# Weight preparation moved to the host: the transpose block is replaced by casting DMAs inside the ffn block

A Trainium2 kernel in raw Bass for eight cores, reviewed for correctness before it was run.

## The reference

~~~python
import numpy as np
import jax
import jax.numpy as jnp
def _softmax(x, axis=-1):
    return jax.nn.softmax(x, axis=axis)
def _gelu(x):
    return jax.nn.gelu(x, approximate=True)
def _silu(x):
    return jax.nn.silu(x)
def _sigmoid(x):
    return jax.nn.sigmoid(x)
def _layernorm(x, axis=-1, eps=1e-5):
    m = jnp.mean(x, axis=axis, keepdims=True)
    v = jnp.var(x, axis=axis, keepdims=True)
    return (x - m) / jnp.sqrt(v + eps)
def _scatter_add(tgt, idx, src, axis=0):
    return tgt.at[idx].add(src)
def _segment_sum(src, seg, n):
    return jax.ops.segment_sum(src, seg, n)
kernel_name = 'mk_recurrent_d1_jaxref_1024_c9a68d'
def setup_inputs(seed: int = 0):
    np.random.seed(seed)
    _w = jnp.asarray
    def _L0_attn_setup():
        import jax, jax.numpy as jnp
        import numpy as np
        B, L, E, H, G, W, D = (2, 4096, 1024, 16, 2, 256, 64)
        def _rope(q, k, sin, cos):
            qe, qo = (q[..., ::2], q[..., 1::2])
            ke, ko = (k[..., ::2], k[..., 1::2])
            q_rot = jnp.concatenate([qe * cos - qo * sin, qe * sin + qo * cos], axis=-1)
            k_rot = jnp.concatenate([ke * cos - ko * sin, ke * sin + ko * cos], axis=-1)
            return (q_rot, k_rot)
        key = jax.random.key(seed)
        ks = jax.random.split(key, 8)
        kv_dim = E // (H // G)
        s = 0.02
        return {'x': jax.random.normal(ks[0], (B, L, E), jnp.float32), 'Wq1': jax.random.normal(ks[1], (E, E), jnp.float32) * s, 'Wq2': jax.random.normal(ks[2], (E, E), jnp.float32) * s, 'Wk1': jax.random.normal(ks[3], (E, kv_dim), jnp.float32) * s, 'Wk2': jax.random.normal(ks[4], (E, kv_dim), jnp.float32) * s, 'Wv': jax.random.normal(ks[5], (E, kv_dim), jnp.float32) * s, 'Wout': jax.random.normal(ks[6], (E, E), jnp.float32) * s, 'bout': jnp.zeros((E,), jnp.float32), 'lq1': jnp.full((D,), 0.1, jnp.float32), 'lk1': jnp.full((D,), 0.1, jnp.float32), 'lq2': jnp.full((D,), -0.1, jnp.float32), 'lk2': jnp.full((D,), -0.1, jnp.float32)}
    _L0_attn_in = _L0_attn_setup()
    def _L0_ffn_setup():
        import jax, jax.numpy as jnp
        import numpy as np
        DIM = 1024
        HIDDEN = 3072
        SCALE = 1.0 / 127.0
        def _dequant(w_int, dtype):
            return w_int.astype(dtype) * jnp.asarray(SCALE, dtype)
        key = jax.random.key(seed)
        k_x, k_g, k_u, k_d = jax.random.split(key, 4)
        x = jax.random.normal(k_x, (4, 2048, DIM), dtype=jnp.float32)
        w_gate = jax.random.randint(k_g, (HIDDEN, DIM), -127, 128, dtype=jnp.int32)
        w_up = jax.random.randint(k_u, (HIDDEN, DIM), -127, 128, dtype=jnp.int32)
        w_down = jax.random.randint(k_d, (DIM, HIDDEN), -127, 128, dtype=jnp.int32)
        return {'x': x, 'w_gate': w_gate, 'w_up': w_up, 'w_down': w_down}
    _L0_ffn_in = _L0_ffn_setup()
    _d = {
        "L0_attn_x": _L0_attn_in["x"],
        "L0_attn_Wq1": _L0_attn_in["Wq1"],
        "L0_attn_Wq2": _L0_attn_in["Wq2"],
        "L0_attn_Wk1": _L0_attn_in["Wk1"],
        "L0_attn_Wk2": _L0_attn_in["Wk2"],
        "L0_attn_Wv": _L0_attn_in["Wv"],
        "L0_attn_Wout": _L0_attn_in["Wout"],
        "L0_attn_bout": _L0_attn_in["bout"],
        "L0_attn_lq1": _L0_attn_in["lq1"],
        "L0_attn_lk1": _L0_attn_in["lk1"],
        "L0_attn_lq2": _L0_attn_in["lq2"],
        "L0_attn_lk2": _L0_attn_in["lk2"],
        "L0_ffn_w_gate": _L0_ffn_in["w_gate"],
        "L0_ffn_w_up": _L0_ffn_in["w_up"],
        "L0_ffn_w_down": _L0_ffn_in["w_down"],
    }
    _x0 = _d["L0_attn_x"]
    _d["L0_attn_x"] = jax.random.normal(jax.random.fold_in(jax.random.key(seed), 1), (2, 16384, 1024), dtype=_x0.dtype)
    del _x0
    return _d
def reference(L0_attn_x, L0_attn_Wq1, L0_attn_Wq2, L0_attn_Wk1, L0_attn_Wk2, L0_attn_Wv, L0_attn_Wout, L0_attn_bout, L0_attn_lq1, L0_attn_lk1, L0_attn_lq2, L0_attn_lk2, L0_ffn_w_gate, L0_ffn_w_up, L0_ffn_w_down):
    def _L0_attn_ref(x, Wq1, Wq2, Wk1, Wk2, Wv, Wout, bout, lq1, lk1, lq2, lk2):
        import jax, jax.numpy as jnp
        import numpy as np
        B, L, E, H, G, W, D = (2, 4096, 1024, 16, 2, 256, 64)
        def _rope(q, k, sin, cos):
            qe, qo = (q[..., ::2], q[..., 1::2])
            ke, ko = (k[..., ::2], k[..., 1::2])
            q_rot = jnp.concatenate([qe * cos - qo * sin, qe * sin + qo * cos], axis=-1)
            k_rot = jnp.concatenate([ke * cos - ko * sin, ke * sin + ko * cos], axis=-1)
            return (q_rot, k_rot)
        Bx, Lx, _ = x.shape
        lambda_init = 0.8
        q1 = (x @ Wq1).reshape(Bx, Lx, H, D).transpose(0, 2, 1, 3)
        q2 = (x @ Wq2).reshape(Bx, Lx, H, D).transpose(0, 2, 1, 3)
        k1 = (x @ Wk1).reshape(Bx, Lx, G, D).transpose(0, 2, 1, 3)
        k2 = (x @ Wk2).reshape(Bx, Lx, G, D).transpose(0, 2, 1, 3)
        v = (x @ Wv).reshape(Bx, Lx, G, D).transpose(0, 2, 1, 3)
        pos = jnp.arange(Lx, dtype=jnp.float32)[:, None]
        div = jnp.exp(jnp.arange(0, D, 2, dtype=jnp.float32) * (-np.log(10000.0) / D))
        sin = jnp.sin(pos * div)[None, None]
        cos = jnp.cos(pos * div)[None, None]
        q1, k1 = _rope(q1, k1, sin, cos)
        q2, k2 = _rope(q2, k2, sin, cos)
        lam = jnp.clip(jnp.exp(lq1 @ lk1) - jnp.exp(lq2 @ lk2) + lambda_init, 0.1, 0.9)
        gidx = jnp.arange(H) % G
        k1h, k2h, vh = (k1[:, gidx], k2[:, gidx], v[:, gidx])
        nw = (Lx - W) // (W // 2) + 1
        idx = jnp.arange(nw)[:, None] * (W // 2) + jnp.arange(W)[None, :]
        def win(t):
            return t[:, :, idx, :]
        scale = 1.0 / np.sqrt(D)
        def attn(qw, kw, vw):
            sc = jnp.einsum('bhnqd,bhnkd->bhnqk', qw, kw) * scale
            p = jax.nn.softmax(sc, axis=-1)
            return jnp.einsum('bhnqk,bhnkd->bhnqd', p, vw)
        a1 = attn(win(q1), win(k1h), win(vh))
        a2 = attn(win(q2), win(k2h), win(vh))
        a = a1 - lam * a2
        a = a.reshape(Bx, H, nw * W, D).transpose(0, 2, 1, 3).reshape(Bx, nw * W, E)
        a = a[:, :Lx]
        return a @ Wout + bout
    def _L0_ffn_ref(x, w_gate, w_up, w_down):
        import jax, jax.numpy as jnp
        import numpy as np
        DIM = 1024
        HIDDEN = 3072
        SCALE = 1.0 / 127.0
        def _dequant(w_int, dtype):
            return w_int.astype(dtype) * jnp.asarray(SCALE, dtype)
        wg = _dequant(w_gate, x.dtype)
        wu = _dequant(w_up, x.dtype)
        wd = _dequant(w_down, x.dtype)
        gate = jnp.einsum('bsd,hd->bsh', x, wg)
        up = jnp.einsum('bsd,hd->bsh', x, wu)
        h = jax.nn.silu(gate) * up
        return jnp.einsum('bsh,dh->bsd', h, wd)
    x = L0_attn_x
    xn = _layernorm(x, axis=-1)
    s = _L0_attn_ref(xn, L0_attn_Wq1, L0_attn_Wq2, L0_attn_Wk1, L0_attn_Wk2, L0_attn_Wv, L0_attn_Wout, L0_attn_bout, L0_attn_lq1, L0_attn_lk1, L0_attn_lq2, L0_attn_lk2)
    g = _silu(_L0_ffn_ref(xn, L0_ffn_w_gate, L0_ffn_w_up, L0_ffn_w_down))
    x = x + s * g
    return x
~~~

## The kernel before

This version passed the check below.

Parts that the change does not touch are left out, as marked.

~~~python
import numpy as np
from contextlib import ExitStack
import concourse.bass as bass
import concourse.mybir as mybir
from concourse.bass_utils import run_bass_kernel_spmd
F32 = mybir.dt.float32
BF16 = mybir.dt.bfloat16
I32 = mybir.dt.int32
AF = mybir.ActivationFunctionType
ALU = mybir.AluOpType
AX = mybir.AxisListType
B, L, E, H, G, W, D = 2, 16384, 1024, 16, 2, 256, 64
HID = 3072
NCORE = 8
QPC = 4096
NW = 16
AW = 2176
ACH = AW // 128
PCH = QPC // 128
NCH = PCH + ACH
TGRP = 512
NGRP = QPC // TGRP
CPG = TGRP // 128
U_SHIFT = 12.0
EPS = 1e-5
INV127 = 1.0 / 127.0
INV127SQ = 1.0 / (127.0 * 127.0)
TT_SPLITS = [(0, 512), (512, 512), (1024, 512), (1536, 512), (2048, 128)]
def _rope_tables():
    dpos = np.arange(0, D, 2, dtype=np.float64)
    inv = np.exp(dpos * (-np.log(10000.0) / D))
    pa = np.zeros((64, 64), np.float32)
    pb = np.zeros((64, 64), np.float32)
    for dp in range(32):
        pa[dp, 2 * dp] = 1.0
        pa[32 + dp, 2 * dp + 1] = 1.0
        pb[dp, 2 * dp + 1] = -1.0
        pb[32 + dp, 2 * dp] = 1.0
    z = np.zeros_like(pa)
    pa128 = np.block([[pa, z], [z, pa]])
    pb128 = np.block([[pb, z], [z, pb]])
    paT = np.ascontiguousarray(pa128.T)
    pbT = np.ascontiguousarray(pb128.T)
    freqs128 = np.concatenate([inv, inv, inv, inv])
    return paT, pbT, freqs128
_PAT, _PBT, _FREQS128 = _rope_tables()
def _core_tables(qq):
    a0 = 2048 * qq
    pos = (a0 + np.arange(AW, dtype=np.float64))[None, :]
    ang = _FREQS128[:, None] * pos
    return np.cos(ang).astype(np.float32), np.sin(ang).astype(np.float32)
def build_nc():
    nc = bass.Bass("TRN2", target_bir_lowering=False)
    ap = lambda name, shape, dt, kind: nc.dram_tensor(name, shape, dt, kind=kind).ap()
    x_attn = ap("x_attn", [AW, E], F32, "ExternalInput")
    x_ffn = ap("x_ffn", [QPC, E], F32, "ExternalInput")
    wq1 = ap("wq1", [E, E], F32, "ExternalInput")
    wq2 = ap("wq2", [E, E], F32, "ExternalInput")
    wk1 = ap("wk1", [E, 128], F32, "ExternalInput")
    wk2 = ap("wk2", [E, 128], F32, "ExternalInput")
    wv = ap("wv", [E, 128], F32, "ExternalInput")
    wout = ap("wout", [E, E], F32, "ExternalInput")
    bout = ap("bout", [1, E], F32, "ExternalInput")
    lvec = ap("lvec", [1, 256], F32, "ExternalInput")
    wg_i = ap("wg_i", [HID, E], I32, "ExternalInput")
    wu_i = ap("wu_i", [HID, E], I32, "ExternalInput")
    wd_i = ap("wd_i", [E, HID], I32, "ExternalInput")
    tcos = ap("tcos", [128, AW], F32, "ExternalInput")
    tsin = ap("tsin", [128, AW], F32, "ExternalInput")
    paT = ap("paT", [128, 128], F32, "ExternalInput")
    pbT = ap("pbT", [128, 128], F32, "ExternalInput")
    iden = ap("iden", [128, 128], F32, "ExternalInput")
    out = ap("out", [QPC, E], F32, "ExternalOutput")
    scr_gu = ap("scr_gu", [24 * 128, 2048], BF16, "Internal")
    scr_g = ap("scr_g", [QPC, E], F32, "Internal")
    with ExitStack() as ctx:
        sb = lambda n, s, d: ctx.enter_context(nc.sbuf_tensor(n, s, d))
        mksem = lambda n: ctx.enter_context(nc.semaphore(n))
        ab_scale = sb("ab_scale", [128, NCH], F32)
        ab_bias = sb("ab_bias", [128, NCH], F32)
        ident_sb = sb("ident_sb", [128, 128], BF16)
        ubias = sb("ubias", [128, 1], F32)
        zbias = sb("zbias", [128, 1], F32)
        epsb = sb("epsb", [128, 1], F32)
        ones1 = sb("ones1", [1, 128], F32)
        s_const = mksem("s_const")
        s_iden = mksem("s_iden")
        s_wl = [mksem(f"s_wl{i}") for i in range(3)]
        s_tp = mksem("s_tp")
        s_tev = mksem("s_tev")
        s_tes = mksem("s_tes")
        s_ws = [mksem(f"s_ws{i}") for i in range(2)]
        c01 = ctx.enter_context(ExitStack())
        wdT_sb = c01.enter_context(nc.sbuf_tensor("wdT_sb", [128, 24 * E], BF16))
        wdT_sb3 = wdT_sb[:].rearrange("p (a b) -> p a b", b=E)
        with ExitStack() as c0:
            wrow = [c0.enter_context(nc.sbuf_tensor(f"wrow{i}", [128, HID], BF16)) for i in range(3)]
            stag = [c0.enter_context(nc.sbuf_tensor(f"stag{i}", [128, 8, 128], BF16)) for i in range(2)]
            pstr = [c0.enter_context(nc.psum_tensor(f"pstr{i}", [128, 128], BF16)) for i in range(6)]
            NPI = 56
            nk_of = lambda pi: 8 if pi < 48 else 24
            t0_of = lambda pi: 8 * pi if pi <= 48 else 384 + 24 * (pi - 48)
            def w_src(pi):
                if pi < 24:
                    return wg_i[pi * 128:(pi + 1) * 128, :]
                if pi < 48:
                    return wu_i[(pi - 24) * 128:(pi - 23) * 128, :]
                return wd_i[(pi - 48) * 128:(pi - 47) * 128, :]
            def w_dst(pi, k):
                if pi < 48:
                    return stag[pi % 2][:, k, :]
                return wdT_sb3[:, k, (pi - 48) * 128:(pi - 47) * 128]
            with nc.Block("prep") as blk:
                @blk.gpsimd
                def _(e):
                    e.dma_start(out=ident_sb[:], in_=iden).then_inc(s_iden, 16)
                    for pi in range(NPI):
                        if pi >= 3:
                            e.wait_ge(s_tp, t0_of(pi - 2))
                        e.dma_start(out=wrow[pi % 3][:, 0:128 * nk_of(pi)],
                                    in_=w_src(pi)).then_inc(s_wl[pi % 3], 16)
                @blk.tensor
                def _(e):
                    e.wait_ge(s_iden, 16)
                    for pi in range(NPI):
                        e.wait_ge(s_wl[pi % 3], 16 * (pi // 3 + 1))
                        for k in range(nk_of(pi)):
                            t = t0_of(pi) + k
                            if t >= 6:
                                e.wait_ge(s_tev if t % 2 == 0 else s_tes, (t - 6) // 2 + 1)
                            e.transpose(pstr[t % 6][:], wrow[pi % 3][:, k * 128:(k + 1) * 128],
                                        ident_sb[:]).then_inc(s_tp, 1)
                @blk.vector
                def _(e):
                    e.memset(ubias[:], -U_SHIFT)
                    e.memset(zbias[:], 0.0)
                    e.memset(epsb[:], EPS)
                    e.memset(ones1[:], 1.0).then_inc(s_const, 1)
                    for pi in range(NPI):
                        for k in range(0, nk_of(pi), 2):
                            t = t0_of(pi) + k
                            e.wait_ge(s_tp, t + 1)
                            if k == 0 and 2 <= pi < 48:
                                e.wait_ge(s_ws[pi % 2], 16 * (pi // 2))
                            e.tensor_copy(w_dst(pi, k), pstr[t % 6][:]).then_inc(s_tev, 1)
                @blk.scalar
                def _(e):
                    e.wait_ge(s_const, 1)
                    for pi in range(NPI):
                        for k in range(1, nk_of(pi), 2):
                            t = t0_of(pi) + k
                            e.wait_ge(s_tp, t + 1)
                            if k == 1 and 2 <= pi < 48:
                                e.wait_ge(s_ws[pi % 2], 16 * (pi // 2))
                            e.activation(w_dst(pi, k), pstr[t % 6][:], AF.Identity,
                                         bias=zbias[:], scale=1.0).then_inc(s_tes, 1)
                @blk.sync
                def _(e):
                    for pi in range(48):
                        e.wait_ge(s_tev, t0_of(pi + 1) // 2)
                        e.wait_ge(s_tes, t0_of(pi + 1) // 2)
                        c0_ = 0 if pi < 24 else 1024
                        r0_ = (pi % 24) * 128
                        e.dma_start(out=scr_gu[r0_:r0_ + 128, c0_:c0_ + 1024],
                                    in_=stag[pi % 2][:]).then_inc(s_ws[pi % 2], 16)
        s_x = [mksem(f"s_x{i}") for i in range(2)]
        s_st = mksem("s_st")
        s_mv = mksem("s_mv")
        s_ln = mksem("s_ln")
        s_rs = mksem("s_rs")
        s_nm = mksem("s_nm")
        s_bi = mksem("s_bi")
        s_xe = mksem("s_xe")
        s_xt = mksem("s_xt")
        s_xv = mksem("s_xv")
        s_w = [mksem(f"s_w{i}") for i in range(2)]
        s_gu = mksem("s_gu")
# ... lines 178 to 182 left out
        NM = 24 * NGRP
        with ExitStack() as c1:
            sb1 = lambda n, s, d: c1.enter_context(nc.sbuf_tensor(n, s, d))
            ps1 = lambda n, s, d: c1.enter_context(nc.psum_tensor(n, s, d))
# ... lines 187 to 190 left out
            tmpc = sb1("tmpc", [128, 2], F32)
            xn_tm = sb1("xn_tm", [128, CPG, E], BF16)
            xn_fm = [sb1(f"xn_fm{i}", [128, 8, TGRP], BF16) for i in range(2)]
            wgut = [sb1(f"wgut{i}", [128, 16, 128], BF16) for i in range(2)]
            silu_g = [sb1(f"silu_g{i}", [128, TGRP], BF16) for i in range(2)]
            h_sb = sb1("h_sb", [128, 24, TGRP], BF16)
            g_stage = [sb1(f"g_stage{i}", [128, E], F32) for i in range(2)]
            ps_xt = [ps1(f"ps_xt{i}", [128, 128], BF16) for i in range(2)]
            ps_gu = [ps1(f"ps_gu{i}", [128, TGRP], F32) for i in range(4)]
            ps_dn = [ps1(f"ps_dn{i}", [128, TGRP], F32) for i in range(2)]
            dn_pair = lambda tt: (ps_dn[0], ps_dn[1]) if tt % 2 == 0 else (ps_gu[0], ps_gu[1])
            with nc.Block("ffn") as blk:
                @blk.sync
                def _(e):
                    e.wait_ge(s_ws[0], 16 * 24)
                    e.wait_ge(s_ws[1], 16 * 24)
                    def load_chunk(ch):
                        if ch >= 2:
                            e.wait_ge(s_xe, ch - 1)
                        e.dma_start(out=xc1[ch % 2][:],
                                    in_=x_ffn[ch * 128:(ch + 1) * 128, :]).then_inc(s_x[ch % 2], 16)
                    for cc in range(CPG):
                        load_chunk(cc)
                    for grp in range(NGRP):
                        for m in range(24):
                            if grp + 1 < NGRP and m % 2 == 0 and m < 8:
                                load_chunk((grp + 1) * CPG + m // 2)
                            i = grp * 24 + m
                            if i >= 2:
                                e.wait_ge(s_gu, i - 1)
                            e.dma_start(out=wgut[m % 2][:],
                                        in_=scr_gu[m * 128:(m + 1) * 128, :]).then_inc(s_w[m % 2], 16)
                @blk.tensor
                def _(e):
                    def transposes(grp, t2):
                        for t in (t2, t2 + 1):
                            cc, k = divmod(t, 8)
                            g = grp * 32 + t
                            if k == 0:
                                e.wait_ge(s_xe, grp * CPG + cc + 1)
                            if g >= 2:
                                e.wait_ge(s_xv, g - 1)
                            e.transpose(ps_xt[g % 2][:], xn_tm[:, cc, k * 128:(k + 1) * 128],
                                        ident_sb[:]).then_inc(s_xt, 1)
                    for t2 in range(0, 32, 2):
                        transposes(0, t2)
                    for grp in range(NGRP):
                        fm = xn_fm[grp % 2]
                        for m in range(24):
                            if grp + 1 < NGRP and m >= 8:
                                transposes(grp + 1, (m - 8) * 2)
                            i = grp * 24 + m
                            par = m % 2
                            wt = wgut[par]
                            e.wait_ge(s_w[par], 16 * (i // 2 + 1))
                            if m == 0:
                                e.wait_ge(s_xv, 32 * (grp + 1))
                            if i >= 2:
                                e.wait_ge(s_sg, i - 1)
                                e.wait_ge(s_h, i - 1)
                            if m <= 1 and grp > 0:
                                e.wait_ge(s_g, 4 * grp)
                            for k in range(8):
                                e.matmul(ps_gu[par][:], wt[:, k, :], fm[:, k, :],
                                         start=(k == 0), stop=(k == 7))
                            for k in range(7):
                                e.matmul(ps_gu[2 + par][:], wt[:, 8 + k, :], fm[:, k, :],
                                         start=(k == 0), stop=False)
                            e.matmul(ps_gu[2 + par][:], wt[:, 15, :], fm[:, 7, :],
                                     start=False, stop=True).then_inc(s_gu, 1)
                        for tt in range(CPG):
                            pair = dn_pair(tt)
                            if tt >= 2:
                                e.wait_ge(s_g, grp * 4 + tt - 1)
                            elif tt == 0:
                                if grp > 0:
                                    e.wait_ge(s_g, grp * 4 - 1)
                                e.wait_ge(s_h, (grp + 1) * 24)
                            else:
                                e.wait_ge(s_sg, (grp + 1) * 24)
                            for k in range(24):
                                e.matmul(pair[0][:], h_sb[:, k, tt * 128:(tt + 1) * 128],
                                         wdT_sb3[:, k, 0:512], start=(k == 0), stop=(k == 23))
                            for k in range(23):
                                e.matmul(pair[1][:], h_sb[:, k, tt * 128:(tt + 1) * 128],
                                         wdT_sb3[:, k, 512:1024], start=(k == 0), stop=False)
                            e.matmul(pair[1][:], h_sb[:, 23, tt * 128:(tt + 1) * 128],
                                     wdT_sb3[:, 23, 512:1024], start=False,
                                     stop=True).then_inc(s_dn, 1)
                @blk.vector
                def _(e):
                    def stats(ch):
# ... lines 283 to 291 left out
                        e.tensor_tensor(tmpc[:, par:par + 1], mvb[:, par, 0:1],
                                        ab_scale[:, ch:ch + 1], ALU.mult).then_inc(s_nm, 1)
                        e.wait_ge(s_nm, ch + 1)
                        e.tensor_scalar(ab_bias[:, ch:ch + 1], tmpc[:, par:par + 1],
                                        -1.0, None, ALU.mult).then_inc(s_bi, 1)
                    def evac(grp, t2):
                        for t in (t2, t2 + 1):
                            cc, k = divmod(t, 8)
                            g = grp * 32 + t
                            e.wait_ge(s_xt, g + 1)
                            e.tensor_copy(xn_fm[grp % 2][:, k, cc * 128:(cc + 1) * 128],
                                          ps_xt[g % 2][:]).then_inc(s_xv, 1)
                    for cc in range(CPG):
                        stats(cc)
                    for t2 in range(0, 32, 2):
                        evac(0, t2)
                    for grp in range(NGRP):
                        for m in range(24):
                            if grp + 1 < NGRP:
                                if m % 2 == 0 and m < 8:
                                    stats((grp + 1) * CPG + m // 2)
                                if m >= 8:
                                    evac(grp + 1, (m - 8) * 2)
                            e.wait_ge(s_sg, grp * 24 + m + 1)
                            e.tensor_tensor(h_sb[:, m, :], ps_gu[2 + m % 2][:], silu_g[m % 2][:],
                                            ALU.mult).then_inc(s_h, 1)
                @blk.scalar
                def _(e):
                    def normalise(ch):
                        par = ch % 2
                        e.wait_ge(s_mv, ch + 1)
                        e.activation(lnc[:, par:par + 1], mvb[:, par, 1:2], AF.Ln,
                                     bias=epsb[:], scale=1.0).then_inc(s_ln, 1)
                        e.wait_ge(s_ln, ch + 1)
                        e.activation(ab_scale[:, ch:ch + 1], lnc[:, par:par + 1], AF.Exp,
                                     bias=zbias[:], scale=-0.5).then_inc(s_rs, 1)
                        e.wait_ge(s_x[par], 16 * (ch // 2 + 1))
                        e.wait_ge(s_bi, ch + 1)
                        if ch >= 4:
                            e.wait_ge(s_xv, (ch - 3) * 8)
                        e.activation(xn_tm[:, ch % CPG, :], xc1[par][:], AF.Identity,
                                     bias=ab_bias[:, ch:ch + 1],
                                     scale=ab_scale[:, ch:ch + 1]).then_inc(s_xe, 1)
                    for cc in range(CPG):
                        normalise(cc)
                    for grp in range(NGRP):
                        for m in range(24):
                            if grp + 1 < NGRP and m % 2 == 0 and m < 8:
                                normalise((grp + 1) * CPG + m // 2)
                            i = grp * 24 + m
                            e.wait_ge(s_gu, i + 1)
                            if i >= 2:
                                e.wait_ge(s_h, i - 1)
                            e.activation(silu_g[m % 2][:], ps_gu[m % 2][:], AF.Silu,
                                         bias=zbias[:], scale=INV127).then_inc(s_sg, 1)
                        for tt in range(CPG):
                            j = grp * 4 + tt
# ... lines 349 to 352 left out
                            e.activation(g_stage[tt % 2][:, 0:512], pair[0][:], AF.Silu,
                                         bias=zbias[:], scale=INV127SQ)
                            e.activation(g_stage[tt % 2][:, 512:1024], pair[1][:], AF.Silu,
                                         bias=zbias[:], scale=INV127SQ).then_inc(s_g, 1)
                            e.wait_ge(s_g, j + 1)
                            e.dma_start(out=scr_g[j * 128:(j + 1) * 128, :],
# ... lines 359 to 406 left out
        NHH = NW * H
        NT = 8 * ACH
        with ExitStack() as c2:
            sb2 = lambda n, s, d: c2.enter_context(nc.sbuf_tensor(n, s, d))
# ... lines 411 to 417 left out
            with ExitStack() as cp:
                sbp = lambda n, s, d: cp.enter_context(nc.sbuf_tensor(n, s, d))
                psp = lambda n, s, d: cp.enter_context(nc.psum_tensor(n, s, d))
# ... lines 421 to 457 left out
                NROPE = len(jobs)
                for tb, tn in TT_SPLITS:
                    jobs.append((wv_sb, 0, tb, tn, None))
                with nc.Block("proj") as blk:
                    @blk.gpsimd
                    def _(e):
                        e.wait_ge(s_gw, 16 * PCH)
# ... lines 465 to 472 left out
                        for it in range(NROPE):
                            tn = jobs[it][3]
                            e.wait_ge(s_rv, it + 1)
                            e.tensor_tensor(jobs[it][4], rt1[:, 0:tn], rt2[:, 0:tn],
                                            ALU.add).then_inc(s_rq, 1)
                    @blk.sync
                    def _(e):
                        e.wait_ge(s_gw, 16 * PCH)
                        e.dma_start(out=lv_sb[:], in_=lvec).then_inc(s_lv, 16)
                        for i in range(ACH):
                            if i >= 4:
                                e.wait_ge(s_axe, i - 3)
                            e.dma_start(out=xa_f32[i % 4][:],
                                        in_=x_attn[i * 128:(i + 1) * 128, :]).then_inc(s_xa[i % 4], 16)
                    @blk.tensor
                    def _(e):
                        e.wait_ge(s_lr, 1)
                        e.matmul(ps_lam[:], ones1[:], dots[:, 128:130],
                                 start=True, stop=True).then_inc(s_lb, 1)
                        for i in range(ACH):
                            e.wait_ge(s_axe, i + 1)
                            for k in range(8):
                                t = i * 8 + k
                                if t >= 2:
                                    e.wait_ge(s_axv if t % 2 == 0 else s_axs, t // 2)
                                e.transpose(ps_vt[t % 2][:], xa_tm[:, i % 4, k * 128:(k + 1) * 128],
                                            ident_sb[:]).then_inc(s_axt, 1)
                        e.wait_ge(s_pw, 16 * 9)
                        e.wait_ge(s_axv, NT // 2)
                        e.wait_ge(s_axs, NT // 2)
                        nvt = 0
                        for it, (w_t, m, tb, tn, dst) in enumerate(jobs):
# ... lines 505 to 513 left out
                            if dst is not None:
# ... lines 515 to 518 left out
                                e.matmul(ps_rb[:, 0:tn], pbT_sb[:], qf[:, it % 2, 0:tn],
                                         start=True, stop=True).then_inc(s_rp, 1)
                            else:
                                for jj in range(tn // 128):
                                    if nvt >= 2:
                                        e.wait_ge(s_vv, nvt - 1)
                                    e.transpose(ps_vt[nvt % 2][:], qf[:, it % 2, jj * 128:(jj + 1) * 128],
                                                ident_sb[:]).then_inc(s_vt, 1)
                                    nvt += 1
                    @blk.vector
                    def _(e):
                        e.memset(v0_tm[:], 0.0)
# ... lines 531 to 573 left out
                        for it, (w_t, m, tb, tn, dst) in enumerate(jobs):
                            if dst is not None:
# ... lines 576 to 580 left out
                                e.tensor_tensor(rt2[:, 0:tn], ps_rb[:, 0:tn],
                                                sin_sb[:, tb:tb + tn], ALU.mult).then_inc(s_rv, 1)
                            else:
                                for jj in range(tn // 128):
                                    e.wait_ge(s_vt, nvt + 1)
# ... lines 586 to 590 left out
                                    nvt += 1
                    @blk.scalar
                    def _(e):
                        e.wait_ge(s_lb, 1)
                        e.activation(lamt[:, 2:4], ps_lam[:], AF.Exp,
                                     bias=zbias[:], scale=1.0).then_inc(s_le, 1)
                        for i in range(ACH):
                            par, ch = i % 2, PCH + i
                            e.wait_ge(s_amv, i + 1)
                            e.activation(lnc2[:, par:par + 1], mvb2[:, par, 1:2], AF.Ln,
                                         bias=epsb[:], scale=1.0).then_inc(s_aln, 1)
                            e.wait_ge(s_aln, i + 1)
                            e.activation(ab_scale[:, ch:ch + 1], lnc2[:, par:par + 1], AF.Exp,
                                         bias=zbias[:], scale=-0.5).then_inc(s_ars, 1)
                            e.wait_ge(s_xa[i % 4], 16 * (i // 4 + 1))
                            e.wait_ge(s_abi, i + 1)
                            if i >= 4:
                                e.wait_ge(s_axt, (i - 3) * 8)
                            e.activation(xa_tm[:, i % 4, :], xa_f32[i % 4][:], AF.Identity,
                                         bias=ab_bias[:, ch:ch + 1],
                                         scale=ab_scale[:, ch:ch + 1]).then_inc(s_axe, 1)
                            for k in range(1, 8, 2):
                                t = i * 8 + k
                                e.wait_ge(s_axt, t + 1)
                                e.activation(xna_fm[:, k, i * 128:(i + 1) * 128], ps_vt[t % 2][:],
                                             AF.Identity, bias=zbias[:], scale=1.0).then_inc(s_axs, 1)
                        for it, (w_t, m, tb, tn, dst) in enumerate(jobs):
                            e.wait_ge(s_pj, it + 1)
                            if it >= 2:
                                if it - 2 < NROPE:
                                    e.wait_ge(s_rp, it - 1)
                                else:
                                    e.wait_ge(s_vt, 4 * (it - 1 - NROPE))
                            e.activation(qf[:, it % 2, 0:tn], ps_p[it % 2][:, 0:tn], AF.Identity,
                                         bias=zbias[:], scale=1.0).then_inc(s_qf, 1)
            with ExitStack() as cw:
                sbw = lambda n, s, d: cw.enter_context(nc.sbuf_tensor(n, s, d))
                psw = lambda n, s, d: cw.enter_context(nc.psum_tensor(n, s, d))
# ... lines 629 to 647 left out
                SH = [(0, 0), (0, 1), (1, 0), (1, 1)]
                tail_slot = lambda j: min((j // 4) * 16 + 18 + j % 4, NHH + 2 + j % 4)
                def tails_in(slot):
                    if slot < NHH + 2:
                        return [j for j in range(4 * NW) if tail_slot(j) == slot]
                    return [4 * NW - 4, 4 * NW - 3, 4 * NW - 2, 4 * NW - 1]
                rows256 = lambda t, n: t[n * 256:(n + 1) * 256, :].rearrange("(a p) e -> p a e", p=128)
                with nc.Block("attn") as blk:
                    @blk.sync
                    def _(e):
                        e.dma_start(out=bout_sb[:], in_=bout).then_inc(s_bo, 16)
# ... lines 659 to 667 left out
                        e.wait_ge(s_out[1], 16 * NW // 2)
                    @blk.gpsimd
                    def _(e):
                        e.dma_start(out=wout_sb[:],
                                    in_=wout.rearrange("(k p) n -> p k n", p=128)).then_inc(s_wo, 16)
                        for j in range(4 * NW):
# ... lines 674 to 681 left out
                            e.tensor_tensor(o_stage[par][:, s, half * 512:(half + 1) * 512], prod[:],
                                            x_win[par][:, s, half * 512:(half + 1) * 512],
                                            ALU.add).then_inc(s_os, 1)
                    @blk.tensor
                    def _(e):
                        def scores(hh):
                            n, h = divmod(hh, H)
                            hp, c, po = hh % 2, h // 2, (h % 2) * 64
                            for p in range(2):
                                qb, kb = (q1r, k1r) if p == 0 else (q2r, k2r)
                                if hh >= 2:
                                    e.wait_ge(s_p, 2 * (hh - 2) + p + 1)
# ... lines 694 to 700 left out
                        def values(hh):
                            n, h = divmod(hh, H)
                            hp, g = hh % 2, h % 2
                            vb = v0_tm if g == 0 else v1_tm
                            mhi = 65 if g == 0 else 128
                            e.wait_ge(s_p, 2 * hh + 2)
                            if hh >= 1:
# ... lines 708 to 716 left out
                        def spread(hh):
                            h = hh % H
                            hp, rp = hh % 2, (hh // 2) % 2
                            zp = 64 if h % 2 == 0 else 0
                            e.wait_ge(s_rz, hh + 1)
                            if hh == 0:
# ... lines 723 to 727 left out
                        def project_out(j):
# ... lines 729 to 736 left out
                            if j >= 1:
                                e.wait_ge(s_pr, j)
                            e.matmul(ps_w[:], ones1[:], bout_sb[:, half * 512:(half + 1) * 512],
                                     start=True, stop=False)
                            for k in range(7):
# ... lines 742 to 747 left out
                        for slot in range(NHH + 3):
# ... lines 749 to 754 left out
                            for j in tails_in(slot):
                                project_out(j)
                    @blk.vector
                    def _(e):
                        def evict(hh):
# ... lines 760 to 764 left out
                        def combine(hh):
# ... lines 766 to 769 left out
                            if hh == 0:
                                e.wait_ge(s_lbf, 1)
                            if h == 0 and n >= 2:
                                e.wait_ge(s_ow, 4 * (n - 1))
                            e.tensor_tensor(tcmb[hp][po:po + 64, 0:256], asb_e[hp][po:po + 64, 0:256],
# ... lines 775 to 798 left out
                        for slot in range(NHH + 3):
# ... lines 800 to 803 left out
                            for j in tails_in(slot):
                                gate(j)
                    @blk.scalar
                    def _(e):
                        def fetch_g(n):
                            e.dma_start(out=g_tm[n % 2][:], in_=rows256(scr_g, n)).then_inc(s_gr[n % 2], 16)
                        def exps(hh):
                            hp = hh % 2
                            for p in range(2):
                                e.wait_ge(s_s, 2 * hh + p + 1)
                                if hh >= 2 and p == 0:
                                    e.wait_ge(s_av, hh - 1)
                                e.activation(pe_sb[p][:, hp, :], ps_s[hp][p][:], AF.Exp,
                                             bias=ubias[:], scale=0.125).then_inc(s_p, 1)
                        def recips(hh):
                            rp = (hh // 2) % 2
                            zp = 64 if hh % 2 == 0 else 0
                            e.wait_ge(s_av, hh + 1)
                            if hh >= 4:
                                e.wait_ge(s_bc, hh - 3)
                            e.activation(rz32_sb[zp:zp + 1, rp, :], ps_a[zp:zp + 1, :], AF.Ln,
                                         bias=zbias[zp:zp + 1, :], scale=1.0).then_inc(s_zl, 1)
                            e.wait_ge(s_zl, hh + 1)
                            e.activation(rz_sb[zp:zp + 1, rp, :], rz32_sb[zp:zp + 1, rp, :], AF.Exp,
                                         bias=zbias[zp:zp + 1, :], scale=-1.0).then_inc(s_rz, 1)
                        e.wait_ge(s_gw, 16 * PCH)
                        fetch_g(0)
                        fetch_g(1)
                        for slot in range(NHH + 3):
# ... lines 833 to 836 left out
                            for j in tails_in(slot):
                                if j % 4 == 3 and j // 4 + 2 < NW:
                                    e.wait_ge(s_pr, j + 1)
                                    fetch_g(j // 4 + 2)
    return nc
_BUILD_CACHE = {}
def _get_nc():
    if "nc" not in _BUILD_CACHE:
        _BUILD_CACHE["nc"] = build_nc()
    return _BUILD_CACHE["nc"]
def make_in_maps(x, wq1, wq2, wk1, wk2, wv_, wout_, bout_, lvec, wg, wu, wd):
    iden = np.eye(128, dtype=np.float32)
    in_maps = []
    for core in range(NCORE):
        b, qq = core // 4, core % 4
        cos, sin = _core_tables(qq)
        in_maps.append(dict(
            x_attn=np.ascontiguousarray(x[b, 2048 * qq:2048 * qq + AW, :]),
            x_ffn=np.ascontiguousarray(x[b, 4096 * qq:4096 * (qq + 1), :]),
            wq1=wq1, wq2=wq2, wk1=wk1, wk2=wk2, wv=wv_, wout=wout_, bout=bout_,
            lvec=lvec, wg_i=wg, wu_i=wu, wd_i=wd,
            tcos=cos, tsin=sin, paT=_PAT, pbT=_PBT, iden=iden,
        ))
    return in_maps
def kernel(L0_attn_x, L0_attn_Wq1, L0_attn_Wq2, L0_attn_Wk1, L0_attn_Wk2,
           L0_attn_Wv, L0_attn_Wout, L0_attn_bout, L0_attn_lq1, L0_attn_lk1,
           L0_attn_lq2, L0_attn_lk2, L0_ffn_w_gate, L0_ffn_w_up, L0_ffn_w_down):
    x = np.ascontiguousarray(np.asarray(L0_attn_x, dtype=np.float32))
    f32 = lambda a: np.ascontiguousarray(np.asarray(a, dtype=np.float32))
    i32 = lambda a: np.ascontiguousarray(np.asarray(a, dtype=np.int32))
    lvec = np.concatenate([f32(L0_attn_lq1).ravel(), f32(L0_attn_lk1).ravel(),
                           f32(L0_attn_lq2).ravel(), f32(L0_attn_lk2).ravel()]).reshape(1, 256)
    nc = _get_nc()
    in_maps = make_in_maps(x, f32(L0_attn_Wq1), f32(L0_attn_Wq2), f32(L0_attn_Wk1),
                           f32(L0_attn_Wk2), f32(L0_attn_Wv), f32(L0_attn_Wout),
                           f32(L0_attn_bout).reshape(1, E), lvec,
                           i32(L0_ffn_w_gate), i32(L0_ffn_w_up), i32(L0_ffn_w_down))
    res = run_bass_kernel_spmd(nc, in_maps, core_ids=list(range(NCORE)))
    outp = np.empty((B, L, E), dtype=np.float32)
    for core in range(NCORE):
        b, qq = core // 4, core % 4
        outp[b, 4096 * qq:4096 * (qq + 1), :] = res.results[core]["out"]
    return outp
~~~

## The change

The on-chip prep phase, which transposed the int32 gate, up and down weights through the tensor engine, is removed. The host now lays the weights out in the order the matmuls read them. The Pool queue only casts int32 to bf16, gate and up into the DRAM scratch `scr_gu` and down straight into `wdT_sb`. These DMAs are issued inside the ffn block, so they overlap with the layernorm and the first group's matmuls. Eight `s_cv` semaphores and one `s_wd` semaphore tell the consumers when the data is there.

~~~diff
--- before.py
+++ after.py
@@ -61,11 +61,10 @@
     wv = ap("wv", [E, 128], F32, "ExternalInput")
     wout = ap("wout", [E, E], F32, "ExternalInput")
     bout = ap("bout", [1, E], F32, "ExternalInput")
     lvec = ap("lvec", [1, 256], F32, "ExternalInput")
-    wg_i = ap("wg_i", [HID, E], I32, "ExternalInput")
-    wu_i = ap("wu_i", [HID, E], I32, "ExternalInput")
-    wd_i = ap("wd_i", [E, HID], I32, "ExternalInput")
+    wgu_i = ap("wgu_i", [24 * 128, 2048], I32, "ExternalInput")
+    wd_i = ap("wd_i", [HID, E], I32, "ExternalInput")
     tcos = ap("tcos", [128, AW], F32, "ExternalInput")
     tsin = ap("tsin", [128, AW], F32, "ExternalInput")
     paT = ap("paT", [128, 128], F32, "ExternalInput")
     pbT = ap("pbT", [128, 128], F32, "ExternalInput")
@@ -84,86 +83,13 @@
         epsb = sb("epsb", [128, 1], F32)
         ones1 = sb("ones1", [1, 128], F32)
         s_const = mksem("s_const")
         s_iden = mksem("s_iden")
-        s_wl = [mksem(f"s_wl{i}") for i in range(3)]
-        s_tp = mksem("s_tp")
-        s_tev = mksem("s_tev")
-        s_tes = mksem("s_tes")
-        s_ws = [mksem(f"s_ws{i}") for i in range(2)]
+        s_cv = [mksem(f"s_cv{i}") for i in range(8)]
+        s_wd = mksem("s_wd")
         c01 = ctx.enter_context(ExitStack())
         wdT_sb = c01.enter_context(nc.sbuf_tensor("wdT_sb", [128, 24 * E], BF16))
         wdT_sb3 = wdT_sb[:].rearrange("p (a b) -> p a b", b=E)
-        with ExitStack() as c0:
-            wrow = [c0.enter_context(nc.sbuf_tensor(f"wrow{i}", [128, HID], BF16)) for i in range(3)]
-            stag = [c0.enter_context(nc.sbuf_tensor(f"stag{i}", [128, 8, 128], BF16)) for i in range(2)]
-            pstr = [c0.enter_context(nc.psum_tensor(f"pstr{i}", [128, 128], BF16)) for i in range(6)]
-            NPI = 56
-            nk_of = lambda pi: 8 if pi < 48 else 24
-            t0_of = lambda pi: 8 * pi if pi <= 48 else 384 + 24 * (pi - 48)
-            def w_src(pi):
-                if pi < 24:
-                    return wg_i[pi * 128:(pi + 1) * 128, :]
-                if pi < 48:
-                    return wu_i[(pi - 24) * 128:(pi - 23) * 128, :]
-                return wd_i[(pi - 48) * 128:(pi - 47) * 128, :]
-            def w_dst(pi, k):
-                if pi < 48:
-                    return stag[pi % 2][:, k, :]
-                return wdT_sb3[:, k, (pi - 48) * 128:(pi - 47) * 128]
-            with nc.Block("prep") as blk:
-                @blk.gpsimd
-                def _(e):
-                    e.dma_start(out=ident_sb[:], in_=iden).then_inc(s_iden, 16)
-                    for pi in range(NPI):
-                        if pi >= 3:
-                            e.wait_ge(s_tp, t0_of(pi - 2))
-                        e.dma_start(out=wrow[pi % 3][:, 0:128 * nk_of(pi)],
-                                    in_=w_src(pi)).then_inc(s_wl[pi % 3], 16)
-                @blk.tensor
-                def _(e):
-                    e.wait_ge(s_iden, 16)
-                    for pi in range(NPI):
-                        e.wait_ge(s_wl[pi % 3], 16 * (pi // 3 + 1))
-                        for k in range(nk_of(pi)):
-                            t = t0_of(pi) + k
-                            if t >= 6:
-                                e.wait_ge(s_tev if t % 2 == 0 else s_tes, (t - 6) // 2 + 1)
-                            e.transpose(pstr[t % 6][:], wrow[pi % 3][:, k * 128:(k + 1) * 128],
-                                        ident_sb[:]).then_inc(s_tp, 1)
-                @blk.vector
-                def _(e):
-                    e.memset(ubias[:], -U_SHIFT)
-                    e.memset(zbias[:], 0.0)
-                    e.memset(epsb[:], EPS)
-                    e.memset(ones1[:], 1.0).then_inc(s_const, 1)
-                    for pi in range(NPI):
-                        for k in range(0, nk_of(pi), 2):
-                            t = t0_of(pi) + k
-                            e.wait_ge(s_tp, t + 1)
-                            if k == 0 and 2 <= pi < 48:
-                                e.wait_ge(s_ws[pi % 2], 16 * (pi // 2))
-                            e.tensor_copy(w_dst(pi, k), pstr[t % 6][:]).then_inc(s_tev, 1)
-                @blk.scalar
-                def _(e):
-                    e.wait_ge(s_const, 1)
-                    for pi in range(NPI):
-                        for k in range(1, nk_of(pi), 2):
-                            t = t0_of(pi) + k
-                            e.wait_ge(s_tp, t + 1)
-                            if k == 1 and 2 <= pi < 48:
-                                e.wait_ge(s_ws[pi % 2], 16 * (pi // 2))
-                            e.activation(w_dst(pi, k), pstr[t % 6][:], AF.Identity,
-                                         bias=zbias[:], scale=1.0).then_inc(s_tes, 1)
-                @blk.sync
-                def _(e):
-                    for pi in range(48):
-                        e.wait_ge(s_tev, t0_of(pi + 1) // 2)
-                        e.wait_ge(s_tes, t0_of(pi + 1) // 2)
-                        c0_ = 0 if pi < 24 else 1024
-                        r0_ = (pi % 24) * 128
-                        e.dma_start(out=scr_gu[r0_:r0_ + 128, c0_:c0_ + 1024],
-                                    in_=stag[pi % 2][:]).then_inc(s_ws[pi % 2], 16)
         s_x = [mksem(f"s_x{i}") for i in range(2)]
         s_st = mksem("s_st")
         s_mv = mksem("s_mv")
         s_ln = mksem("s_ln")
@@ -199,12 +125,18 @@
             ps_gu = [ps1(f"ps_gu{i}", [128, TGRP], F32) for i in range(4)]
             ps_dn = [ps1(f"ps_dn{i}", [128, TGRP], F32) for i in range(2)]
             dn_pair = lambda tt: (ps_dn[0], ps_dn[1]) if tt % 2 == 0 else (ps_gu[0], ps_gu[1])
             with nc.Block("ffn") as blk:
+                @blk.gpsimd
+                def _(e):
+                    e.dma_start(out=ident_sb[:], in_=iden).then_inc(s_iden, 16)
+                    for m in range(24):
+                        e.dma_start(out=scr_gu[m * 128:(m + 1) * 128, :],
+                                    in_=wgu_i[m * 128:(m + 1) * 128, :]).then_inc(s_cv[m % 8], 16)
+                        e.dma_start(out=wdT_sb3[:, m, :],
+                                    in_=wd_i[m * 128:(m + 1) * 128, :]).then_inc(s_wd, 16)
                 @blk.sync
                 def _(e):
-                    e.wait_ge(s_ws[0], 16 * 24)
-                    e.wait_ge(s_ws[1], 16 * 24)
                     def load_chunk(ch):
                         if ch >= 2:
                             e.wait_ge(s_xe, ch - 1)
                         e.dma_start(out=xc1[ch % 2][:],
@@ -217,8 +149,10 @@
                                 load_chunk((grp + 1) * CPG + m // 2)
                             i = grp * 24 + m
                             if i >= 2:
                                 e.wait_ge(s_gu, i - 1)
+                            if grp == 0:
+                                e.wait_ge(s_cv[m % 8], 16 * (m // 8 + 1))
                             e.dma_start(out=wgut[m % 2][:],
                                         in_=scr_gu[m * 128:(m + 1) * 128, :]).then_inc(s_w[m % 2], 16)
                 @blk.tensor
                 def _(e):
@@ -231,8 +165,9 @@
                             if g >= 2:
                                 e.wait_ge(s_xv, g - 1)
                             e.transpose(ps_xt[g % 2][:], xn_tm[:, cc, k * 128:(k + 1) * 128],
                                         ident_sb[:]).then_inc(s_xt, 1)
+                    e.wait_ge(s_iden, 16)
                     for t2 in range(0, 32, 2):
                         transposes(0, t2)
                     for grp in range(NGRP):
                         fm = xn_fm[grp % 2]
@@ -262,8 +197,10 @@
                             pair = dn_pair(tt)
                             if tt >= 2:
                                 e.wait_ge(s_g, grp * 4 + tt - 1)
                             elif tt == 0:
+                                if grp == 0:
+                                    e.wait_ge(s_wd, 16 * 24)
                                 if grp > 0:
                                     e.wait_ge(s_g, grp * 4 - 1)
                                 e.wait_ge(s_h, (grp + 1) * 24)
                             else:
@@ -300,8 +237,12 @@
                             g = grp * 32 + t
                             e.wait_ge(s_xt, g + 1)
                             e.tensor_copy(xn_fm[grp % 2][:, k, cc * 128:(cc + 1) * 128],
                                           ps_xt[g % 2][:]).then_inc(s_xv, 1)
+                    e.memset(ubias[:], -U_SHIFT)
+                    e.memset(zbias[:], 0.0)
+                    e.memset(epsb[:], EPS)
+                    e.memset(ones1[:], 1.0).then_inc(s_const, 1)
                     for cc in range(CPG):
                         stats(cc)
                     for t2 in range(0, 32, 2):
                         evac(0, t2)
@@ -331,8 +272,9 @@
                             e.wait_ge(s_xv, (ch - 3) * 8)
                         e.activation(xn_tm[:, ch % CPG, :], xc1[par][:], AF.Identity,
                                      bias=ab_bias[:, ch:ch + 1],
                                      scale=ab_scale[:, ch:ch + 1]).then_inc(s_xe, 1)
+                    e.wait_ge(s_const, 1)
                     for cc in range(CPG):
                         normalise(cc)
                     for grp in range(NGRP):
                         for m in range(24):
@@ -845,17 +787,20 @@
         _BUILD_CACHE["nc"] = build_nc()
     return _BUILD_CACHE["nc"]
 def make_in_maps(x, wq1, wq2, wk1, wk2, wv_, wout_, bout_, lvec, wg, wu, wd):
     iden = np.eye(128, dtype=np.float32)
+    tiles = lambda w: w.reshape(24, 128, 8, 128).transpose(0, 3, 2, 1).reshape(24 * 128, 1024)
+    wgu = np.ascontiguousarray(np.concatenate([tiles(wg), tiles(wu)], axis=1))
+    wdt = np.ascontiguousarray(wd.T)
     in_maps = []
     for core in range(NCORE):
         b, qq = core // 4, core % 4
         cos, sin = _core_tables(qq)
         in_maps.append(dict(
             x_attn=np.ascontiguousarray(x[b, 2048 * qq:2048 * qq + AW, :]),
             x_ffn=np.ascontiguousarray(x[b, 4096 * qq:4096 * (qq + 1), :]),
             wq1=wq1, wq2=wq2, wk1=wk1, wk2=wk2, wv=wv_, wout=wout_, bout=bout_,
-            lvec=lvec, wg_i=wg, wu_i=wu, wd_i=wd,
+            lvec=lvec, wgu_i=wgu, wd_i=wdt,
             tcos=cos, tsin=sin, paT=_PAT, pbT=_PBT, iden=iden,
         ))
     return in_maps
 def kernel(L0_attn_x, L0_attn_Wq1, L0_attn_Wq2, L0_attn_Wk1, L0_attn_Wk2,
~~~

## The check

The check is the build for the chip, then a run in the instruction-level simulator with its race detector on. The run must end, and the outputs must be finite and agree with the reference within bounds. The ways it can end:

A. it passes
B. a data race: two accesses to the same memory (SBUF, PSUM or DRAM) that nothing orders, a PSUM bank conflict among them
C. a semaphore race: a wait that different increments can meet, or an increment or clear that is not ordered with a wait and can change what the wait sees
D. deadlock or hang: instructions wait on each other for ever, whether the build finds the cycle, the simulator stops, or the run times out
E. NaN or inf turns up in an output or on the way
F. wrong values: finite, but they differ from the reference by more than the check allows
G. a read of memory that was never written or still holds another tile's data, or an access out of bounds
H. the build refuses the kernel: no space, an operand or instruction that the hardware rules do not allow, or a check of the builder such as low-precision accumulation
I. the chip stops the program with an error

## The review, before the run

**Layouts.** The removed path stored `scr_gu[m*128+p, k*128+j] = wg[m*128+j, k*128+p]`. The host's `w.reshape(24, 128, 8, 128).transpose(0, 3, 2, 1)` takes [m, j, k, p] to [m, p, k, j], which is the same matrix. Gate fills columns 0 to 1023 and up fills 1024 to 2047, matching `wt[:, k, :]` and `wt[:, 8 + k, :]`. For the down weights, the old tile held `wd[e, k*128+p]`. `wd.T` gives the same value at row `m*128+p`. Safe.

**Dtypes and build.** The casts are int32 to bf16 (float32 to bf16 for `ident_sb`), issued from gpsimd, where a casting DMA belongs. Integers up to 127 are exact in bf16. The DRAM-to-DRAM cast is new here, but shapes agree at [128, 2048]. SBUF and PSUM use only falls, because `wrow`, `stag` and `pstr` are gone. Input names match `in_maps`.

**Constants.** The four memsets now precede `stats` on vector. Scalar executes `e.wait_ge(s_const, 1)` before its first `normalise`, the same pattern as before. `ident_sb` is covered by `e.wait_ge(s_iden, 16)` before the first transpose. Later readers sit behind the end of the block.

**`wdT_sb`.** Twenty-four DMAs add 16 each to `s_wd`. Tensor waits for `16 * 24` before the first down projection. That is the full total, so no subset of increments can meet it. Safe even with all of them in flight.

**Progress.** gpsimd waits for nothing in this block, so it cannot close a cycle. Sync waits on `s_cv` only in group 0, and each target is reachable: three DMAs per semaphore, targets 16, 32 and 48. Later groups reread `scr_gu` from the same sync stream, after those waits.

**`s_cv`, the least trusted place.** The writer is `.then_inc(s_cv[m % 8], 16)` for m = 0 to 23, and the issuing loop contains no wait. DMAs 0, 8 and 16 all target `s_cv[0]`, and nothing holds DMA 8 until DMA 0 has completed or been consumed. The reader is `e.wait_ge(s_cv[m % 8], 16 * (m // 8 + 1))`.

For m = 0 the target is 16, a partial count. The increments of DMAs 0 and 8 are both able to supply it. The Trainium skill's "DMA: Bandwidth & Descriptors" page says that a DMA's 16 comes from up to 16 engines that finish independently. It adds that two DMAs in flight on one semaphore can fill the count before the earlier one has landed.

For example, ten engines finished with DMA 0 and six of those finished with DMA 8 also give 16. Six engines' shares of rows 0 to 127 could then still be stale when `wgut[0]` is loaded. The m = 8 wait for 32 has the same fault against DMA 16. Only the third waits, for 48, take the whole total.

Fifteen other DMAs sit between DMA 0 and DMA 8 on the Pool queue, so in practice the distance is large. Distance is not an ordering, and being on one queue does not make a count of 16 here mean that DMA 0 is complete. The rings `s_x`, `s_w`, `s_xa`, and the old `s_wl`, whose issue code is visible, make the next DMA on a semaphore wait for the previous one's consumer. `s_cv` lacks that guard. 24 semaphores, or a wait on gpsimd before reuse, would cure it.

A race detector working from ordering should object at the first partial wait. If it treats one Pool queue as completing in order, the version passes, since nothing else looks wrong. It might also report the unordered `scr_gu` write and read as a data race.

**Other buffers.** `wgut`, `xc1`, `xn_tm`, `ps_gu` and `ps_dn` keep their old waits and are unchanged.

Chances: A 0.25, B 0.07, C 0.60, D 0.02, E 0.01, F 0.01, G 0.01, H 0.02, I 0.01.

Forecast: C.

## The result

The version failed with a semaphore race.

~~~text
SemaphoreRace: SP (I-104) waits for semaphore $102 s_cv0 >= 16, which can be met by Pool (I-46) (incremented it to 16) and also by Pool (I-78) (incremented it to 48): on hardware the wait may pass after either.
~~~

## The repair

A later version passed the same check. Against the failing version:

~~~diff
--- before.py
+++ after.py
@@ -78,19 +78,19 @@
         ab_scale = sb("ab_scale", [128, NCH], F32)
         ab_bias = sb("ab_bias", [128, NCH], F32)
         ident_sb = sb("ident_sb", [128, 128], BF16)
         ubias = sb("ubias", [128, 1], F32)
         zbias = sb("zbias", [128, 1], F32)
         epsb = sb("epsb", [128, 1], F32)
         ones1 = sb("ones1", [1, 128], F32)
         s_const = mksem("s_const")
         s_iden = mksem("s_iden")
-        s_cv = [mksem(f"s_cv{i}") for i in range(8)]
+        s_cv = [mksem(f"s_cv{i}") for i in range(24)]
         s_wd = mksem("s_wd")
         c01 = ctx.enter_context(ExitStack())
         wdT_sb = c01.enter_context(nc.sbuf_tensor("wdT_sb", [128, 24 * E], BF16))
         wdT_sb3 = wdT_sb[:].rearrange("p (a b) -> p a b", b=E)
         s_x = [mksem(f"s_x{i}") for i in range(2)]
         s_st = mksem("s_st")
         s_mv = mksem("s_mv")
         s_ln = mksem("s_ln")
         s_rs = mksem("s_rs")
@@ -125,19 +125,19 @@
             ps_gu = [ps1(f"ps_gu{i}", [128, TGRP], F32) for i in range(4)]
             ps_dn = [ps1(f"ps_dn{i}", [128, TGRP], F32) for i in range(2)]
             dn_pair = lambda tt: (ps_dn[0], ps_dn[1]) if tt % 2 == 0 else (ps_gu[0], ps_gu[1])
             with nc.Block("ffn") as blk:
                 @blk.gpsimd
                 def _(e):
                     e.dma_start(out=ident_sb[:], in_=iden).then_inc(s_iden, 16)
                     for m in range(24):
                         e.dma_start(out=scr_gu[m * 128:(m + 1) * 128, :],
-                                    in_=wgu_i[m * 128:(m + 1) * 128, :]).then_inc(s_cv[m % 8], 16)
+                                    in_=wgu_i[m * 128:(m + 1) * 128, :]).then_inc(s_cv[m], 16)
                         e.dma_start(out=wdT_sb3[:, m, :],
                                     in_=wd_i[m * 128:(m + 1) * 128, :]).then_inc(s_wd, 16)
                 @blk.sync
                 def _(e):
                     def load_chunk(ch):
                         if ch >= 2:
                             e.wait_ge(s_xe, ch - 1)
                         e.dma_start(out=xc1[ch % 2][:],
                                     in_=x_ffn[ch * 128:(ch + 1) * 128, :]).then_inc(s_x[ch % 2], 16)
@@ -145,19 +145,19 @@
                         load_chunk(cc)
                     for grp in range(NGRP):
                         for m in range(24):
                             if grp + 1 < NGRP and m % 2 == 0 and m < 8:
                                 load_chunk((grp + 1) * CPG + m // 2)
                             i = grp * 24 + m
                             if i >= 2:
                                 e.wait_ge(s_gu, i - 1)
                             if grp == 0:
-                                e.wait_ge(s_cv[m % 8], 16 * (m // 8 + 1))
+                                e.wait_ge(s_cv[m], 16)
                             e.dma_start(out=wgut[m % 2][:],
                                         in_=scr_gu[m * 128:(m + 1) * 128, :]).then_inc(s_w[m % 2], 16)
                 @blk.tensor
                 def _(e):
                     def transposes(grp, t2):
                         for t in (t2, t2 + 1):
                             cc, k = divmod(t, 8)
                             g = grp * 32 + t
                             if k == 0:
~~~

## Which parts matter

Each of these was run through the same check:

- only the part of the repair at lines 87 to 87 (from `s_cv = [mksem(f"s_cv{i}") for i in range(8)]`) of the failing version: failed with a semaphore race, as before
- only the part of the repair at lines 134 to 134 (from `in_=wgu_i[m * 128:(m + 1) * 128, :]).then_inc(s_cv[m % 8], 16)`) of the failing version: was refused by the build ("IndexError: list index out of range /   line 814, in kernel: nc = _get_nc() /   line 787, in _get_nc: _BUILD_CACHE["nc"] = build_nc()")
- only the part of the repair at lines 154 to 154 (from `e.wait_ge(s_cv[m % 8], 16 * (m // 8 + 1))`) of the failing version: was refused by the build ("IndexError: list index out of range /   line 814, in kernel: nc = _get_nc() /   line 787, in _get_nc: _BUILD_CACHE["nc"] = build_nc()")
- the repair without its part at lines 87 to 87 (from `s_cv = [mksem(f"s_cv{i}") for i in range(8)]`) of the failing version: was refused by the build ("IndexError: list index out of range /   line 814, in kernel: nc = _get_nc() /   line 787, in _get_nc: _BUILD_CACHE["nc"] = build_nc()")
- the repair without its part at lines 134 to 134 (from `in_=wgu_i[m * 128:(m + 1) * 128, :]).then_inc(s_cv[m % 8], 16)`) of the failing version: failed with a semaphore race, as before
- the repair without its part at lines 154 to 154 (from `e.wait_ge(s_cv[m % 8], 16 * (m // 8 + 1))`) of the failing version: deadlocked ("DeadlockException: Deadlock detected! / simulate(): machine quiescent with 5 timeline(s) still parked — deadlock: /   core 0 I-133: parked on SemWait { wait: SyncWait { sync_type: semaphore, id: 102, ant_name: Some("s_cv0"), wait_mode: sem_ge_imm, wait_value: Some(32), wait_reg: None }, receive_overhead_ns: 0 }")

## Why

The fault is one semaphore shared by several transfers, with a wait on part of its total. Pool issues `.then_inc(s_cv[m % 8], 16)` for m = 0 to 23, so `s_cv[0]` receives 16 from each of trips 0, 8 and 16. The Pool loop contains no wait, so all three DMAs may be outstanding together. SP reads the count with `e.wait_ge(s_cv[m % 8], 16 * (m // 8 + 1))`, whose targets on `s_cv[0]` are 16, 32 and 48.

A target of 16 on that semaphore occurs only in SP's trip m = 0 of group 0, so that is the wait in the message. The message names two increments that can meet it. I-46 raised the count to 16, so it is the first to arrive, and I-78 raised it to 48, so it is the third. The numbers fit trips 0 and 16, because each Pool trip issues two DMAs and sixteen trips make 32, which is 78 − 46.

The wait is meant to say "rows 0 to 127 of `scr_gu` are written". Nothing orders trip 16's DMA after that wait, or after the completion of trip 0's DMA. A count of 16 therefore does not identify which DMA supplied it. The wait for 32 at m = 8 has the same weakness by arithmetic. The wait for 48 takes the whole total and does not.

The repair makes three edits. The list grows to `for i in range(24)`, Pool increments `s_cv[m]`, and SP waits for `e.wait_ge(s_cv[m], 16)`. Each semaphore now has one DMA as its only source, and its wait asks for that DMA's full 16. Nothing else can meet the wait, so this cures the fault rather than hiding it.

The runs of parts separate the three roles:

- **Larger list alone.** This still failed with a semaphore race, as before. More semaphores do nothing until they are used.
- **New increment or new wait alone, or both without the larger list.** The build refused all three with `IndexError: list index out of range`, because an index reaches past 7.
- **Larger list and new wait, old increment.** This failed with a semaphore race, as before. `s_cv[0]` still collects three increments while SP waits for 16. The increment line is therefore the one that removes the race.
- **Larger list and new increment, old wait.** This deadlocked. In Pool's code only trip 0 increments `s_cv[0]`, so its total is 16. In SP's code the trip m = 0 wait for 16 comes first, and the trip m = 8 wait asks for 32. SP parks there (`s_cv0`, `wait_value: Some(32)`) for an increment that no instruction makes. The new wait is needed to match the new increment.

All three edits are needed together. The host relayout, the operands and issue order of the casting DMAs, `s_wd`, the moved memsets and the waits on `s_iden` and `s_const` are unchanged in the version that passed, so none of them by itself makes the check fail. `s_wd` also collects 24 unguarded increments, but its only wait is for the total, `16 * 24`.

The evidence does not settle why the message pairs the first increment with the third and omits trip 8's. It also does not show whether the checker would have reported the other `s_cv` semaphores, since only one message is printed.

## On a chip

It could do harm: the Trainium skill's "DMA: Bandwidth & Descriptors" page says a DMA's 16 comes from engines that finish independently, and that two DMAs in flight on one semaphore can fill the count before the earlier one has landed. SP could then load `wgut[0]` from `scr_gu` rows not yet fully written, giving wrong numbers with no error. Fifteen other Pool DMAs lie between trips 0 and 8, so how often this would happen is unknown; no chip run is shown.

## The review in hindsight

The review was right on letter and line. The deciding step was to ask whether each target was the full total: "For m = 0 the target is 16, a partial count." It joined that to the observation that "the issuing loop contains no wait", and contrasted `s_wd`, whose single wait takes everything. It also refused to let queue distance stand for order: "Distance is not an ordering".

Its worked example paired DMAs 0 and 8, while the tool named the increments to 16 and to 48. The review had already listed DMA 16 among the sources of `s_cv[0]`, so the mechanism is unchanged. Its remedy of 24 semaphores is the repair that passed; its other one, a wait on gpsimd before reuse, is not run.

## What to carry to other kernels

When DMAs are issued ahead without waits, list for each semaphore every increment that can be outstanding at each wait. Check whether the wait's target counts every increment that could have reached the semaphore by then, the completed ones included; a wait for part of that total can be met by the wrong transfer when nothing orders the uncounted transfers after that wait or after the completion of the counted ones. Giving each transfer in flight its own semaphore cured this here, but the increment and the wait must be re-indexed together: with the list enlarged, changing only the wait left the race, and changing only the increment deadlocked.
